# A change to a kernel

A Trainium2 kernel in raw Bass. Each change is traced through the code before it is run; then its result is given, and at the end why.

## The kernel

This version passes the check below. Parts that the changes do not touch are left out, as marked.

~~~python
from contextlib import ExitStack
import concourse.bass as bass
from concourse import mybir
F32 = mybir.dt.float32
F32R = mybir.dt.float32r
BF16 = mybir.dt.bfloat16
ACT = mybir.ActivationFunctionType
ALU = mybir.AluOpType
AX_X = mybir.AxisListType.X
P = 128
BATCH, SEQ, HID = 4, 256, 256
KC = HID // P
NT = SEQ // P
HEADS, KV, HD = 16, 4, 128
UNITS = HEADS // 2
EXPERTS, INNER, SHARED, TOP_K = 16, 176, 704, 4
CHUNKS = -(-(EXPERTS * INNER + SHARED) // P)
EXPERT_CHUNKS = EXPERTS * INNER // P
# ... lines 19 to 26 left out
HALF = BATCH * SEQ // 2
RAW = 4
SPLITS = 10
LOOKAHEAD = 3
SHARED_CHUNKS = CHUNKS - EXPERT_CHUNKS
TOKEN_TILES = BATCH * NT
REGION = BATCH * SEQ
TILES = TOP_K * BATCH * SEQ // P + EXPERTS - 1
BLOCKS = EXPERTS * REGION // P + EXPERTS
ROW = 276
AT_COEF = HID
AT_TOKEN = HID + EXPERTS
GU = 2 * INNER
HALF_INNER = INNER // 2
# ... lines 41 to 47 stand in the diff
def build(nc, x_d, wq_d, wk_d, wv_d, wo_d, gate_d, up_d, down_d, c_d, wmod_d,
          cos_d, sin_d, ident_d, causal_d, select_d, out_d):
    with ExitStack() as ctx:
        def sb(name, shape, dt):
            return ctx.enter_context(nc.sbuf_tensor(name, shape, dt))
        def sem(name):
            return ctx.enter_context(nc.semaphore(name))
        def at(scope, name, shape, dt):
            return scope.enter_context(nc.sbuf_tensor(name, shape, dt))
        xs = sb("xs", [P, BATCH, NT, HID], F32)
        gb = sb("gb", [P, BATCH, HID], F32)
# ... lines 59 to 78 left out
        probs20 = sb("probs20", [P, NT, EXPERTS + 4], F32)
        top8 = sb("top8", [P, NT, 8], F32)
        left20 = sb("left20", [P, NT, EXPERTS + 4], F32)
        chosen = sb("chosen", [P, NT, EXPERTS], BF16)
        so_far = sb("so_far", [P, EXPERTS], BF16)
        order = sb("order", [P, NT, EXPERTS], F32)
        nth = sb("nth", [P, NT, EXPERTS], F32)
# ... lines 86 to 92 stand in the diff
        ends = sb("ends", [P, EXPERTS], F32)
        past = sb("past", [P, EXPERTS], F32)
        past_tiles = sb("past_tiles", [P, EXPERTS], F32)
        at_tile = sb("at_tile", [P, 6], F32)
        table = sb("table", [1, 2, P], I32)
        zeros = sb("zeros", [P, EXPERTS], F32)
        ints = sb("ints", [P, 96], I32)
        nums = sb("nums", [P, 96], F32)
        token = sb("token", [P, TOKEN_TILES], I32)
        csel = sb("csel", [P, 4], F32)
        chosen_coef = sb("chosen_coef", [P, 2, EXPERTS], F32)
        ids = sb("ids", [P, IDS], I32)
        of_expert, of_nth, of_step, of_tile, of_tiles = nums[:, 0:16], nums[:, 16:20], nums[:, 20:27], nums[:, 27:28], nums[:, 32:32 + TILES]
        with ExitStack() as scope:
            wo = at(scope, "wo", [P, 2, HEADS, HID], F32R)
            v = at(scope, "v", [P, 2, NT, KV * HD], F32R)
            qT = at(scope, "qT", [P, 2, 2, 2, SEQ], F32R)
            kT = at(scope, "kT", [P, 2, 2, SEQ], F32R)
            pT = at(scope, "pT", [P, 2, 2 * SEQ + 2 * P], F32R)
            oT = at(scope, "oT", [P, 2, 2, SEQ], F32R)
            spare = at(scope, "spare", [P, 1024], F32)
            kwork = at(scope, "kwork", [P, 512], F32)
            cosT = at(scope, "cosT", [P, SEQ], F32)
            sinT = at(scope, "sinT", [P, SEQ], F32)
            hbuf = at(scope, "hbuf", [P, KC, SEQ], F32)
            z = at(scope, "z", [P, NT, HID], F32)
            ybuf = at(scope, "ybuf", [P, NT, HID], F32)
# ... lines 120 to 122 left out
            wv = at(scope, "wv", [P, 2, KC, KV * HD], F32R)
            hT = at(scope, "hT", [P, 2, KC, BATCH * SEQ], F32R)
            ga = at(scope, "ga", [P, BATCH, HID], F32)
# ... lines 126 to 134 stand in the diff
                ones = at(inner, "ones", [P, P], F32)
                gw = at(inner, "gw", [P, 2, KC, GW], F32R)
                gw_raw = at(inner, "gw_raw", [P, KC, GW], F32)
                cT = at(inner, "cT", [P, KC, BATCH], F32)
                ce = at(inner, "ce", [P, 3, KC, BATCH], F32)
                gate_cols = at(inner, "gate_cols", [P, BATCH, 2, KC], F32)
                gate_sign = at(inner, "gate_sign", [P, BATCH, 2, KC], F32)
        with ExitStack() as scope:
            at(scope, "below_shared", [P, EXPERTS // 2 * W_EXPERT], F32)
            at(scope, "below_act", [P, 3584 - 4 * HALF], F32)
            on_act = at(scope, "on_act", [P, 2, 2, HALF], F32)
            sgu = at(scope, "sgu", [P, SHARED_CHUNKS, 2, KC, 2, P], F32R)
            sdn = at(scope, "sdn", [P, SHARED_CHUNKS, 2, HID], F32R)
            sact = at(scope, "sact", [P, 2, 2, HALF], F32R)
        with ExitStack() as scope:
            w_all = at(scope, "w_all", [P, EXPERTS, W_EXPERT], F32R)
            act_of = at(scope, "act_of", [P, 2, INNER], F32)
            at(scope, "above_act_of", [P, 512 - 2 * INNER], F32)
            out_of = at(scope, "out_of", [P, 4, HID], F32)
            xT = at(scope, "xT", [P, 2, 2, KC, P], F32R)
            with ExitStack() as inner:
                past_free = at(inner, "past_free", [P, TILES, EXPERTS + 1], BF16)
            aT = at(scope, "aT", [P, 2, 2, 2, P], F32R)
            x_of_tile = at(scope, "x_of_tile", [P, 3, ROW], F32)
            one_of = at(scope, "one_of", [P, TILES, EXPERTS], BF16)
            silu_of_tile = at(scope, "silu_of_tile", [P, 2, INNER], F32)
        with ExitStack() as scope:
            summed = at(scope, "summed", [P, SUMS, BATCH, NT, HID], F32)
        shared_add = out_of[:, :, :].rearrange("p (r t) n -> p r t n", r=2)
        w_gu = w_all[:, :, 0:W_GU].rearrange("p e (s c g n) -> p e s c g n", s=2, c=KC, g=2)
        w_dn = w_all[:, :, W_GU:W_EXPERT].rearrange("p e (s k n) -> p e s k n", s=2, k=2)
# ... lines 166 to 170 left out
        wmod = [work[:, 0:KC * 2 * HID].rearrange("p (c n) -> p c n", c=KC), wmod_rest]
        silu = [on_act[:, r, 0, :] for r in range(2)]
        prod = [on_act[:, r, 1, :] for r in range(2)]
        x_rows = nc.dram_tensor("x_rows", (BLOCKS * P, ROW), F32).ap()
        sums_d = [nc.dram_tensor(f"sums{i}", (REGION + P, HID), F32).ap() for i in range(SUMS)]
# ... lines 176 to 193 left out
        yt_ps = [bank[i][:, 0:HID] for i in (6, 7)]
        in_c, in_mod, in_mod_rest, in_x, in_x_rest, in_rope, in_ident, in_causal, in_gw = (sem(n) for n in (
            "in_c", "in_mod", "in_mod_rest", "in_x", "in_x_rest", "in_rope", "in_ident", "in_causal", "in_gw"))
        raw_in = [sem(f"raw_in{i}") for i in range(RAW)]
        c_step, mod_cols, cols_out, gates_step, diag_ok, mod_rows, rows_out = (sem(n) for n in (
            "c_step", "mod_cols", "cols_out", "gates_step", "diag_ok", "mod_rows", "rows_out"))
        consts, half_ok = sem("consts"), sem("half_ok")
        hi_split, dve_lo, pool_lo, gw_split = (sem(n) for n in ("hi_split", "dve_lo", "pool_lo", "gw_split"))
        ln_step, rstd_ok, z_ok, zT_ok, h_ok, h_hi, h_lo = (sem(n) for n in (
            "ln_step", "rstd_ok", "z_ok", "zT_ok", "h_ok", "h_hi", "h_lo"))
        q_ok, q_rot, q_cos, q_sin, q_add, q_hi, q_lo = (sem(n) for n in (
            "q_ok", "q_rot", "q_cos", "q_sin", "q_add", "q_hi", "q_lo"))
        k_ok, k_rot, k_cos, k_sin, k_add, k_hi, k_lo = (sem(n) for n in (
            "k_ok", "k_rot", "k_cos", "k_sin", "k_add", "k_hi", "k_lo"))
        v_ok, v_hi, v_lo = (sem(n) for n in ("v_ok", "v_hi", "v_lo"))
        s_ok, max_ok, exp_ok, rsum_ok, norm_ok = (sem(n) for n in ("s_ok", "max_ok", "exp_ok", "rsum_ok", "norm_ok"))
        pT_ok, pT_hi, pT_lo, o_ok, o_hi, o_lo = (sem(n) for n in ("pT_ok", "pT_hi", "pT_lo", "o_ok", "o_hi", "o_lo"))
# ... lines 211 to 218 stand in the diff
            "g_ok", "u_ok", "silu_ok", "prod_ok", "a_hi", "a_lo", "down_ok"))
        fin_ok, fin_added = sem("fin_ok"), sem("fin_added")
        x_in = [sem(f"x_in{i}") for i in range(3)]
# ... lines 222 to 228 stand in the diff
        wv_v = wv_d.rearrange("(c p) n -> p c n", p=P)
        wo_v = wo_d.rearrange("(h p) n -> p h n", p=P)
        x_v = x_d.rearrange("b (t p) n -> p b t n", p=P)
# ... lines 232 to 241 left out
        SHARED_AT = SPLITS
        SHARED_ORDER = [EXPERT_CHUNKS + n for n in (0, 1, 2, 3, 5, 4)]
        EXPERTS_AT = SHARED_AT + SHARED_CHUNKS
        HALF_OF_EXPERTS = (("dn", 0), ("gu", 0, 2), ("gu", 2, 2), ("dn", 2), ("gu", 4, 2),
                           ("dn", 4), ("gu", 6, 2), ("gu", 8, 2), ("dn", 6), ("gu", 10, 1))
        expert_pieces = [(kind, first + half * (EXPERTS // 2 if kind == "dn" else EXPERT_CHUNKS // 2), *n)
                         for half in range(2) for kind, first, *n in HALF_OF_EXPERTS]
        PIECES = EXPERTS_AT + len(expert_pieces)
        SECOND_HALF_AT = EXPERTS_AT + len(HALF_OF_EXPERTS)
        LAST_OF_FIRST_AT = EXPERTS_AT + 7
        def gu_parts(first, n):
            parts, f = [], first * P
            while f < (first + n) * P:
                end = min((first + n) * P, (f // P + 1) * P, (f // INNER + 1) * INNER)
                parts.append((f // INNER, f % INNER, f // P - first, f % P, end - f))
                f = end
            return parts
        def piece_with(e):
            at = {}
            for i, (kind, first, *n) in enumerate(expert_pieces):
                holds = [first, first + 1] if kind == "dn" else [part[0] for part in gu_parts(first, n[0])]
# ... lines 263 to 270 stand in the diff
            engine.wait_ge(dve_lo, i + 1 - len([j for j in BY_POOL if j <= i]))
        def raw_piece(i):
            return raw[:, i % RAW, :].rearrange("p (c n) -> p c n", c=splits[i][2])
        def loads_of(i):
            return 2 if SHARED_AT <= i < EXPERTS_AT else 1
# ... lines 276 to 283 left out
        def gu_piece(i):
            return raw[:, i % RAW, :].rearrange("p (c k g n) -> p c k g n", k=KC, g=2, n=P)
        def dn_piece(i):
            return raw[0:HALF_INNER, i % RAW, :].rearrange("p (e k n) -> p e k n", e=2, k=2)
# ... lines 288 to 299 left out
        def _(sp):
            wmod_v = wmod_d.rearrange("(c p) n -> p c n", p=P)
            sp.dma_start(cT[:, :, :], c_d.rearrange("p (c b) -> p c b", c=KC)).then_inc(in_c, 16)
            sp.dma_start(wmod[0], wmod_v[:, :, 0:2 * HID]).then_inc(in_mod, 16)
            sp.dma_start(xs[:, 0], x_v[:, 0]).then_inc(in_x, 16)
            sp.dma_start(ident[:, :], ident_d).then_inc(in_ident, 16)
            for i in range(2):
                sp.dma_start(raw_piece(i), splits[i][0]).then_inc(raw_in[i], 16)
            sp.dma_start(cosT[:, :], cos_d).then_inc(in_rope, 16)
            sp.dma_start(sinT[:, :], sin_d).then_inc(in_rope, 16)
            sp.dma_start(xs[:, 1:BATCH], x_v[:, 1:BATCH]).then_inc(in_x_rest, 16)
            for i in range(2, RAW):
                sp.dma_start(raw_piece(i), splits[i][0]).then_inc(raw_in[i], 16)
            sp.dma_start(causal[:, :, :], causal_d.rearrange("p (j n) -> p j n", j=2)).then_inc(in_causal, 16)
            sp.dma_start(wmod[1][:, :, :], wmod_v[:, :, 2 * HID:6 * HID]).then_inc(in_mod_rest, 16)
            sp.dma_start(gw_raw[:, :, :], gate_d.rearrange("(c p) n -> p c n", p=P)).then_inc(in_gw, 16)
            for i in range(RAW, SPLITS):
                wait_split(sp, i - RAW)
                sp.dma_start(raw_piece(i), splits[i][0]).then_inc(raw_in[i % RAW], 16)
            sp.wait_ge(blank_ok, 2)
            for s in range(SUMS):
                sp.dma_start(sums_d[s].rearrange("(k p) n -> p k n", p=P),
                             blank[:, 0:HID].unsqueeze(1).to_broadcast([P, REGION // P + 1, HID])).then_inc(sums_zero, 16)
            for k in range(0, BLOCKS, BLOCKS // 4):
                sp.dma_start(x_rows[k * P:(k + BLOCKS // 4) * P, :].rearrange("(k p) n -> p k n", p=P),
                             blank[:, :].unsqueeze(1).to_broadcast([P, BLOCKS // 4, ROW])).then_inc(rows_zero, 16)
            for i in range(SHARED_AT, EXPERTS_AT):
                wait_split(sp, i - RAW)
                c = SHARED_ORDER[i - SHARED_AT]
                sp.dma_start(raw[:, i % RAW, 0:512], up_d[c]).then_inc(raw_in[i % RAW], 16)
                sp.dma_start(raw[:, i % RAW, 512:768], down_d[c]).then_inc(raw_in[i % RAW], 16)
            down_rows = down_d.rearrange("c p n -> (c p) n")
            def load_expert_piece(i):
                wait_split(sp, i - RAW)
                kind, first, *n = expert_pieces[i - EXPERTS_AT]
                if kind == "dn":
                    sp.dma_start(raw[0:HALF_INNER, i % RAW, :].rearrange("r (k n) -> r k n", n=HID),
                                 down_rows[first * INNER:(first + 2) * INNER, :].rearrange("(k r) n -> r k n", r=HALF_INNER)).then_inc(raw_in[i % RAW], 16)
                else:
                    sp.dma_start(raw[:, i % RAW, 0:n[0] * 512].rearrange("p (c n) -> p c n", n=512),
                                 up_d[first:first + n[0]].rearrange("c p n -> p c n")).then_inc(raw_in[i % RAW], 16)
# ... lines 341 to 347 stand in the diff
                    if t >= 3:
                        sp.wait_ge(xt_ok, t - 2)
                        sp.wait_ge(x_read, t - 2)
                    start = sp.snap(reg, min_val=0, max_val=(BLOCKS - 1) * P)
                    sp.dma_start(x_of_tile[:, t % 3, :], x_rows[bass.ds(start, P), :]).then_inc(x_in[t % 3], 16)
                    if 1 <= t < 1 + PIECES - SECOND_HALF_AT:
# ... lines 354 to 363 stand in the diff
                else:
                    sp.wait_ge(x2_of_last, 1)
                sp.dma_start(out_v[:, b], xs[:, b]).then_inc(out_ok, 16)
            sp.wait_ge(out_ok, 16 * BATCH)
        @block.tensor
        def _(pe):
# ... lines 370 to 479 left out
            def rows_back(b, ps):
                pe.wait_ge(h_ok, norm2(b) + 1)
                to = ps[:, :].rearrange("p (t n) -> p t n", t=NT)
# ... lines 483 to 485 left out
                tr.then_inc(hb_ok, 1)
            def ranks(b):
                pe.wait_ge(chosen_ok, b + 1)
                pe.wait_ge(so_far_ok, b + 1)
                nc.tensor.matmul(rank_ps, ones_bf[:, :], so_far[:, :].unsqueeze(1).to_broadcast([P, NT, EXPERTS]), start=True, stop=False, skip_group_check=True)
                nc.tensor.matmul(rank_ps, earlier[:, :], chosen[:, :, :], start=False, stop=False, skip_group_check=True)
                nc.tensor.matmul(rank_ps[:, 1, :], ones_bf[:, :], chosen[:, 0, :], start=False, stop=True, skip_group_check=True).then_inc(rank_ok, 1)
            def totals():
                pe.wait_ge(so_far_ok, BATCH + 1)
                pe.wait_ge(rank_out, BATCH)
# ... lines 496 to 501 left out
            def gate_or_up(s, i):
                n, half = s % SHARED_CHUNKS, s // SHARED_CHUNKS
                ps, ready = ((g_ps, g_ok), (u_ps, u_ok))[i]
                if half == 0:
                    wait_split(pe, SHARED_AT + n)
# ... lines 507 to 603 left out
            def batch(b, first, last):
                for p in range(UNITS):
# ... lines 606 to 623 left out
                    if not first:
# ... lines 625 to 633 left out
                        if p == 7:
                            pe.wait_ge(row_ok, b)
# ... lines 636 to 643 left out
                    if ahead < UNITS or not last:
# ... lines 645 to 649 left out
                        if ap % 2 == 0:
# ... lines 651 to 654 left out
                            else:
                                pe.wait_ge(*{3: (h_ok, norm2(b - 1) + 1), 5: (rexp_ok, b), 7: (rank_out, b)}[p])
# ... lines 657 to 695 left out
            pe.wait_ge(rank_out, b)
# ... lines 697 to 753 left out
        def _(act):
            nc.scalar.preload_act_table(ACT.Exp)
            def h_split(l, b):
                act.wait_ge(h_ok, l + 1)
                nc.scalar.activation(hT[:, 0, :, b * SEQ:(b + 1) * SEQ], h_of(l)[:, :, :], ACT.Copy).then_inc(h_hi, 1)
            def split_hi(i):
                act.wait_ge(raw_in[i % RAW], raw_landed(i))
                if i < SHARED_AT:
                    to = nc.scalar.activation(splits[i][1][:, 0], raw_piece(i), ACT.Copy)
                elif i < EXPERTS_AT:
# ... lines 764 to 766 left out
                    to = nc.scalar.activation(sdn[:, n, 0, :], raw[:, i % RAW, 512:768], ACT.Copy)
                else:
# ... lines 769 to 776 left out
                    if kind == "dn":
                        to = nc.scalar.activation(w_dn[0:HALF_INNER, first:first + 2, 0], dn_piece(i), ACT.Copy)
                    else:
                        for e, off, c, col, m in gu_parts(first, n[0]):
                            to = nc.scalar.activation(w_gu[:, e, 0, :, :, off:off + m], gu_piece(i)[:, c, :, :, col:col + m], ACT.Copy)
                to.then_inc(hi_split, 1)
            def rotate_q(b, p):
# ... lines 784 to 788 left out
                nc.scalar.activation(rot[64:128, r], q_ps[0:64, :, :], ACT.Copy).then_inc(q_rot, 1)
            def rotate_k(b, g):
# ... lines 791 to 795 left out
                nc.scalar.activation(krot[64:128, :], misc[0:64, 0:SEQ], ACT.Copy).then_inc(k_rot, 1)
# ... lines 797 to 809 left out
            def pT_split(b, p):
# ... lines 811 to 814 left out
                nc.scalar.activation(pT[:, 0, 0:2 * SEQ], bank[4][:, :], ACT.Copy).then_inc(pT_hi, 1)
                nc.scalar.activation(pT[:, 0, 2 * SEQ:], bank[5][:, 0:2 * P], ACT.Copy).then_inc(pT_hi, 1)
            def o_split(b, p):
# ... lines 818 to 821 left out
                nc.scalar.activation(oT[:, 0], o_ps[:, :, :], ACT.Copy).then_inc(o_hi, 1)
            def v_split(b, t):
# ... lines 824 to 826 left out
                nc.scalar.activation(v[:, 0, t, :], misc[:, :], ACT.Copy).then_inc(v_hi, 1)
# ... lines 828 to 833 left out
            def rows_copy(b):
                act.wait_ge(mod_rows, b + 1)
                nc.scalar.activation(ga[:, b, :], misc[:, 0:HID], ACT.Copy)
# ... lines 837 to 845 stand in the diff
            split_hi(1)
            h_split(0, 0)
            split_hi(2)
# ... lines 849 to 909 left out
            def act_hi(s):
# ... lines 911 to 914 left out
                nc.scalar.activation(sact[rows, r, 0, :], prod[r][rows], ACT.Copy).then_inc(a_hi, 1)
            def x_split(t):
# ... lines 917 to 919 left out
                nc.scalar.activation(xT[:, t % 2, 0], xt_ps[t % 2], ACT.Copy).then_inc(x_hi, 1)
# ... lines 921 to 925 left out
            def act_of_split(t):
# ... lines 927 to 929 left out
                nc.scalar.activation(aT[0:HALF_INNER, t % 2, 0], at_ps[t % 2][0:HALF_INNER], ACT.Copy).then_inc(at_hi, 1)
            def expert_out(t):
# ... lines 932 to 934 left out
                else:
                    act.wait_ge(sum_in[(t - 4) % SUMS], 16 * ((t - 4) // SUMS + 1))
                nc.scalar.activation(out_of[:, t % 4, :], yt_ps[t % 2], ACT.Copy).then_inc(out_of_ok, 1)
# ... lines 938 to 977 left out
        def _(dve):
            def norm_stats(n, at, rows):
# ... lines 980 to 990 left out
                nc.vector.tensor_tensor(ve[:, at], mv[:, at, :, 1], ve[:, at], ALU.add).then_inc(ln_step, 1)
# ... lines 992 to 1001 left out
            def modulate(l, b, shift):
# ... lines 1003 to 1005 left out
                if l == norm2(b) and b > 0:
                    dve.wait_ge(hb_ok, b)
                zT = misc[:, :].rearrange("p (c n) -> p c n", c=KC)
                for c in range(KC):
                    i = nc.vector.tensor_scalar(h_of(l)[:, c, :], zT[:, c, :], modc[:, shift + 1, c, b:b + 1],
                                                modc[:, shift, c, b:b + 1], ALU.mult, ALU.add)
                i.then_inc(h_ok, 1)
            def h_rest(l, b):
                dve.wait_ge(h_hi, l + 1)
                at = slice(b * SEQ, (b + 1) * SEQ)
                nc.vector.tensor_tensor(hT[:, 1, :, at], h_of(l)[:, :, :], hT[:, 0, :, at].bitcast(F32), ALU.subtract).then_inc(h_lo, 1)
            def split_lo(i):
                dve.wait_ge(hi_split, i + 1)
# ... lines 1019 to 1027 stand in the diff
                if not (b == 0 and p < 2):
                    dve.wait_ge(q_add, u - 1)
                nc.vector.tensor_tensor(qcos[:, r], q_ps[:, :, :], cosT[:, :].unsqueeze(1).to_broadcast([P, 2, SEQ]), ALU.mult).then_inc(q_cos, 1)
            def k_times_cos(b, g):
# ... lines 1032 to 1035 left out
                nc.vector.tensor_tensor(kcos, misc[:, 0:SEQ], cosT[:, :], ALU.mult).then_inc(k_cos, 1)
            def q_split(b, p):
# ... lines 1038 to 1043 left out
                nc.vector.tensor_tensor(qT[:, r, 1], rot[:, r], qT[:, r, 0].bitcast(F32), ALU.subtract).then_inc(q_lo, 1)
            def k_split(b, g):
# ... lines 1046 to 1051 left out
                nc.vector.tensor_tensor(kT[:, r, 1, :], krot, kT[:, r, 0, :].bitcast(F32), ALU.subtract).then_inc(k_lo, 1)
# ... lines 1053 to 1059 left out
            def reciprocals(b, p):
# ... lines 1061 to 1065 left out
                nc.vector.reciprocal(rsum[:, r, :, 1:3], sums[:, r, :, 1:2].to_broadcast([P, 2, 2])).then_inc(rsum_ok, 1)
# ... lines 1067 to 1072 left out
            def o_rest(b, p):
                u = UNITS * b + p
                dve.wait_ge(o_hi, u + 1)
                nc.vector.tensor_tensor(oT[:, 1], o_ps[:, :, :], oT[:, 0].bitcast(F32), ALU.subtract).then_inc(o_lo, 1)
            def v_rest(b, t):
                dve.wait_ge(v_hi, NT * b + t + 1)
                nc.vector.tensor_tensor(v[:, 1, t, :], misc[:, :], v[:, 0, t, :].bitcast(F32), ALU.subtract).then_inc(v_lo, 1)
            def clamp_gates():
                dve.wait_ge(mod_cols, 3)
                for j in range(2):
                    nc.vector.tensor_scalar(modc[:, 2 + j], mod_ps[1][:, j], float(j), None, ALU.add)
# ... lines 1084 to 1088 left out
                nc.vector.tensor_scalar(sign, sign, -1.0, None, ALU.add).then_inc(gates_step, 1)
                dve.wait_ge(gates_step, 2)
                nc.vector.tensor_tensor(g, g, sign, ALU.mult).then_inc(gates_step, 1)
                dve.wait_ge(gates_step, 3)
                nc.vector.scalar_tensor_tensor(g, g, 0.25, sign, ALU.max, ALU.mult).then_inc(gates_step, 1)
# ... lines 1094 to 1100 stand in the diff
                dve.wait_ge(blank_ok, 1)
                nc.vector.tensor_copy(blank[:, AT_TOKEN:AT_TOKEN + 1].bitcast(I32), ints[:, 28:29]).then_inc(blank_ok, 1)
                dve.wait_ge(in_causal, 16)
                nc.vector.tensor_scalar(earlier[:, :], causal[:, 0, :], 0.0, None, ALU.is_lt)
            def gate_y(b):
# ... lines 1106 to 1108 left out
                by = ga[:, b, :].unsqueeze(1).to_broadcast([P, NT, HID])
                nc.vector.tensor_tensor(ybuf[:, :, :], y_ps[:, :, :], by, ALU.mult).then_inc(y_read, 1)
            def logits_out(b):
# ... lines 1112 to 1114 left out
                nc.vector.tensor_copy(lt[0:GW, :], misc[0:GW, 0:SEQ]).then_inc(lt_out, 1)
# ... lines 1116 to 1127 left out
            def routing(b):
# ... lines 1129 to 1131 left out
                for t in range(NT):
                    i = nc.vector.tensor_scalar(probs20[:, t, 0:EXPERTS], rexp[:, t, :], rtot[:, 1, t:t + 1], None, ALU.mult)
                after_it(i)
                nc.vector.tensor_scalar(sg[:, 1], sg[:, 0], 1.0, None, ALU.add)
                for t in range(NT):
                    i = nc.vector.max(top8[:, t, :], probs20[:, t, 0:EXPERTS])
                after_it(i)
                after_it(nc.vector.memset(top8[:, :, TOP_K:8], SENTINEL))
                nc.vector.reciprocal(sig[:, b, :].unsqueeze(2), sg[:, 1])
                for t in range(NT):
                    i = nc.vector.match_replace(left20[:, t, :], top8[:, t, :], probs20[:, t, :], -1.0)
                after_it(i)
# ... lines 1144 to 1154 stand in the diff
                for t in range(NT):
                    i = nc.vector.tensor_tensor_scan(order[:, t, :], chosen[:, t, :], zeros[:, :], 0.0, ALU.add, ALU.add)
                after_it(i)
                after_it(nc.vector.tensor_tensor(nth[:, :, :], order[:, :, :], chosen[:, :, :], ALU.mult))
                after_it(nc.vector.tensor_tensor(pick[:, :, :, :], nth[:, :, :].unsqueeze(2).to_broadcast([P, NT, TOP_K, EXPERTS]),
                                                 of_nth.unsqueeze(1).unsqueeze(3).to_broadcast([P, NT, TOP_K, EXPERTS]), ALU.is_equal))
            def ranks_out(b):
                dve.wait_ge(rank_ok, b + 1)
                nc.vector.tensor_tensor(place[:, :, :], rank_ps, of_expert.unsqueeze(1).to_broadcast([P, NT, EXPERTS]), ALU.add).then_inc(rank_out, 1)
            def slots(b):
                after_it = counter(slot_step, SLOT_STEPS * b + 3)
                dve.wait_ge(rank_out, b + 1)
# ... lines 1167 to 1173 stand in the diff
            def table_of_tiles():
                after_it = counter(table_step, 0)
                s16, tb, rel = at_tile[:, 0:1], at_tile[:, 1:2], at_tile[:, 2:3]
                dve.wait_ge(count_ok, 1)
                after_it(nc.vector.tensor_tensor(over[:, :, :], count_ps.unsqueeze(2).to_broadcast([P, EXPERTS, 7]),
                                                 of_step.unsqueeze(1).to_broadcast([P, EXPERTS, 7]), ALU.is_gt))
                after_it(nc.vector.tensor_reduce(counts[:, :], over[:, :, :], AX_X, ALU.add))
                after_it(nc.vector.tensor_scalar(n_tiles[:, :], counts[:, :], 1.0, None, ALU.add))
                after_it(nc.vector.tensor_tensor_scan(ends[:, :], n_tiles[:, :], zeros[:, :], 0.0, ALU.add, ALU.add))
                after_it(nc.vector.tensor_scalar(past[:, :], ends[:, :], of_tile, None, ALU.is_le))
                nc.vector.tensor_reduce(s16, past[:, :], AX_X, ALU.add)
                after_it(nc.vector.tensor_tensor(past_tiles[:, :], past[:, :], n_tiles[:, :], ALU.mult))
                after_it(nc.vector.tensor_reduce(tb, past_tiles[:, :], AX_X, ALU.add))
                nc.vector.tensor_scalar(at_tile[:, 4:5], s16, float(EXPERTS - 1), None, ALU.min)
                after_it(nc.vector.scalar_tensor_tensor(rel, s16, float(REGION // P), tb, ALU.mult, ALU.subtract))
                nc.vector.tensor_scalar(at_tile[:, 5:6], rel, of_tile, float(P), ALU.add, ALU.mult).then_inc(at_tile_ok, 1)
            def table_out():
                dve.wait_ge(tableT_ok, 1)
                nc.vector.tensor_copy(table[:, :, :], misc[0:1, P:3 * P].rearrange("p (j n) -> p j n", j=2)).then_inc(table_ok, 1)
# ... lines 1193 to 1209 left out
            def act_rest(s):
                r, rows = s % 2, rows_of(s)
                dve.wait_ge(a_hi, s + 1)
                nc.vector.tensor_tensor(sact[rows, r, 1, :], prod[r][rows], sact[rows, r, 0, :].bitcast(F32), ALU.subtract).then_inc(a_lo, 1)
# ... lines 1214 to 1220 left out
            def take_row(t):
                dve.wait_ge(x_in[t % 3], 16 * (t // 3 + 1))
                if t >= IDS:
                    dve.wait_ge(sum_in[t % SUMS], 16 * ((t - IDS) // SUMS + 1))
# ... lines 1225 to 1227 left out
            def x_rest(t):
                dve.wait_ge(x_hi, t + 1)
                nc.vector.tensor_tensor(xT[:, t % 2, 1], xt_ps[t % 2], xT[:, t % 2, 0].bitcast(F32), ALU.subtract).then_inc(x_lo, 1)
# ... lines 1231 to 1237 left out
            def act_of_rest(t):
                dve.wait_ge(at_hi, t + 1)
                nc.vector.tensor_tensor(aT[0:HALF_INNER, t % 2, 1], at_ps[t % 2][0:HALF_INNER], aT[0:HALF_INNER, t % 2, 0].bitcast(F32), ALU.subtract).then_inc(at_lo, 1)
# ... lines 1241 to 1244 left out
            nc.vector.memset(so_far[:, :], 0.0).then_inc(so_far_ok, 1)
            dve.wait_ge(c_step, 1)
            nc.vector.tensor_scalar(ce[:, 1], ce[:, 0], 1.0, None, ALU.add).then_inc(c_step, 1)
# ... lines 1248 to 1383 left out
            shared_out(0)
            ranks_out(b)
            slots(b)
# ... lines 1387 to 1407 stand in the diff
            x_rest(1)
            shared_out(2)
            shared_out(3)
            expert_act(0)
            for i in range(TILES):
                if i + 2 < TILES:
                    take_row(i + 2)
                    x_rest(i + 2)
# ... lines 1416 to 1429 stand in the diff
            def power(n, at):
                pool.wait_ge(ln_step, 3 * n + 3)
                if not (isinstance(n, int) and n <= stats2(0)):
                    pool.wait_ge(z_ok, norm2(n - 3) + 1)
                nc.gpsimd.tensor_tensor(rstd[:, at], ve[:, at], neg_half[:, at], ALU.pow).then_inc(rstd_ok, 1)
            def split_lo(i):
                pool.wait_ge(hi_split, i + 1)
                if i < SHARED_AT:
                    to = nc.gpsimd.tensor_tensor(splits[i][1][:, 1], raw_piece(i), splits[i][1][:, 0].bitcast(F32), ALU.subtract)
                elif i < EXPERTS_AT:
                    n = i - SHARED_AT
                    gu, dn = [at.rearrange("p k g n -> p (k g n)") for at in (sgu[:, n, 0], sgu[:, n, 1])], sdn[:, n]
                    nc.gpsimd.tensor_tensor(gu[1], raw[:, i % RAW, 0:512], gu[0].bitcast(F32), ALU.subtract)
                    to = nc.gpsimd.tensor_tensor(dn[:, 1, :], raw[:, i % RAW, 512:768], dn[:, 0, :].bitcast(F32), ALU.subtract)
                else:
                    kind, first, n = expert_pieces[i - EXPERTS_AT]
                    for e, off, c, col, m in gu_parts(first, n):
                        to = nc.gpsimd.tensor_tensor(w_gu[:, e, 1, :, :, off:off + m], gu_piece(i)[:, c, :, :, col:col + m],
                                                     w_gu[:, e, 0, :, :, off:off + m].bitcast(F32), ALU.subtract)
                to.then_inc(pool_lo, 1)
            def q_rope(b, p):
                u, r = UNITS * b + p, p % 2
                pool.wait_ge(q_rot, u + 1)
                nc.gpsimd.tensor_tensor(rot[:, r], rot[:, r], sinT[:, :].unsqueeze(1).to_broadcast([P, 2, SEQ]), ALU.mult).then_inc(q_sin, 1)
                pool.wait_ge(q_sin, u + 1)
                pool.wait_ge(q_cos, u + 1)
                nc.gpsimd.tensor_tensor(rot[:, r], rot[:, r], qcos[:, r], ALU.add).then_inc(q_add, 1)
            def k_rope(b, g):
# ... lines 1458 to 1462 left out
                nc.gpsimd.tensor_tensor(krot, krot, kcos, ALU.add).then_inc(k_add, 1)
            def norm_probs(b, p):
# ... lines 1465 to 1467 left out
                by = rsum[:, r].rearrange("p h k -> p (h k)").unsqueeze(2).to_broadcast([P, 6, P])
                nc.gpsimd.tensor_tensor(e, e, by, ALU.mult).then_inc(norm_ok, 1)
            def add_x(b):
                pool.wait_ge(y_read, b + 1)
                nc.gpsimd.tensor_tensor(xs[:, b], xs[:, b], ybuf[:, :, :], ALU.add).then_inc(x1_ok, 1)
            def gate_diagonals(b):
# ... lines 1474 to 1477 left out
                nc.gpsimd.tensor_tensor(ybuf[:, :, :].rearrange("p t (c n) -> p (t c) n", c=KC), ident[:, :].unsqueeze(1).to_broadcast([P, 2 * KC, P]),
                                        gate_cols[:, b].rearrange("p j k -> p (j k)").unsqueeze(2).to_broadcast([P, 2 * KC, P]), ALU.mult).then_inc(diag_ok, 1)
            def scatter(b, t, k):
                pool.wait_ge(row_ok, b + 1)
# ... lines 1482 to 1488 stand in the diff
            def add_rows(t):
                pool.wait_ge(out_of_ok, t + 1)
                pool.wait_ge(x_read, t + 1)
                if t < SUMS:
                    pool.wait_ge(sums_zero, 16 * SUMS)
                else:
                    pool.wait_ge(sum_in[t % SUMS], 16 * (t // SUMS))
                nc.gpsimd.indirect_dma_start(sums_d[t % SUMS][:, :], bass.IndirectOffsetOnAxis(ids[:, t % IDS:t % IDS + 1], 0),
                                             out_of[:, t % 4, :], None, compute_op=ALU.add).then_inc(sum_in[t % SUMS], 16)
# ... lines 1498 to 1504 left out
            nc.gpsimd.iota(token[:, :], [[P, TOKEN_TILES]], 0, 1).then_inc(int_ok, 1)
# ... lines 1506 to 1516 left out
            def batch(b, first, last):
                for p in range(UNITS):
# ... lines 1519 to 1539 left out
                    if last and p >= 4:
                        split_lo(SHARED_AT + p - 4)
                    if first and p == 0:
                        split_lo(5)
# ... lines 1544 to 1546 left out
            add_x(b)
            power(stats2(b), OF_NORM2)
            split_lo(SHARED_AT + 4)
            split_lo(SHARED_AT + 5)
# ... lines 1551 to 1578 stand in the diff
    inv = f(1.0) / np.power(f(10000.0), np.arange(0, HD, 2, dtype=f) / f(HD)).astype(f)
    ang = np.arange(SEQ, dtype=f)[None, :] * inv[:, None]
    root = f(HD ** -0.25)
    cos = np.concatenate([np.cos(ang), np.cos(ang)]) * root
# ... lines 1583 to 1588 left out
    return cos.astype(f), sin.astype(f), np.eye(P, dtype=f), causal.astype(f), select
# ... lines 1590 to 1625 left out
~~~

## The check

Each version is built for the chip and then run in the instruction-level simulator with its race detector on. The run must end, and the outputs must be finite and agree with the reference within bounds. A version can fail by a data race, a semaphore race, a deadlock, NaN or inf, wrong values, a read of memory that it has not written, or a refusal by the build. The simulator fills memory that was never written with NaN and refuses most reads of bytes that still belong to an earlier tile. The race detector takes semaphore waits and drains, with what follows from them, as order. Queue order serves between TensorE's matmuls and transposes, except in the row-tile case below; on another engine it does not order a compute instruction's write after an earlier compute instruction's read, whatever the distance. It also counts as data races, when nothing orders them, two engines on one PSUM bank and 32-partition quadrant, reads included; two matmuls from different row tiles of one tiling mode into one bank and quadrant; and two Pool instructions in which different Q7 cores both read or both write the same 16 partitions, the cores being counted from each operand's start partition. A wait on an engine's compute instruction covers its earlier compute instructions. Most reads of SBUF or PSUM bytes last written under another tensor's name are refused, padding included.

## Change 1, to the kernel above

~~~diff
--- before.py
+++ after.py
@@ -41,7 +41,7 @@
 W_GU = 2 * KC * GU
 W_DN = 2 * 2 * HID
 W_EXPERT = W_GU + W_DN
-SUMS = 2
+SUMS = 3
 IDS = 8
 I32 = mybir.dt.int32
 U32 = mybir.dt.uint32
@@ -86,7 +86,7 @@
         place = sb("place", [P, NT, EXPERTS], F32)
         pick = sb("pick", [P, NT, TOP_K, EXPERTS], F32)
         slot = sb("slot", [P, NT, TOP_K], F32)
-        slot_of = sb("slot_of", [P, NT, TOP_K], I32)
+        slot_of = sb("slot_of", [P, 2, NT, TOP_K], I32)
         counts = sb("counts", [P, EXPERTS], F32)
         over = sb("over", [P, EXPERTS, 7], F32)
         n_tiles = sb("n_tiles", [P, EXPERTS], F32)
@@ -126,9 +126,11 @@
             with ExitStack() as inner:
                 wmod_rest = at(inner, "wmod_rest", [P, KC, 4 * HID], F32)
             with ExitStack() as inner:
-                row = at(inner, "row", [P, NT, ROW], F32)
+                row = at(inner, "row", [P, 2, NT, ROW], F32)
                 hbuf2 = at(inner, "hbuf2", [P, KC, SEQ], F32)
                 lt = at(inner, "lt", [P, SEQ], F32)
+            with ExitStack() as inner:
+                at(inner, "first_row", [P, NT * ROW], F32)
                 blank = at(inner, "blank", [P, ROW], F32)
             with ExitStack() as inner:
                 at(inner, "above_rows", [P, 2048], F32)
@@ -211,8 +213,9 @@
         d_ok, y_read, x1_ok = (sem(n) for n in ("d_ok", "y_read", "x1_ok"))
         lt_ok, lt_out, l_ok, rmax_ok, rexp_ok, r_step = (sem(n) for n in ("lt_ok", "lt_out", "l_ok", "rmax_ok", "rexp_ok", "r_step"))
         int_ok, num_ok, blank_ok, rows_zero, sums_zero = (sem(n) for n in ("int_ok", "num_ok", "blank_ok", "rows_zero", "sums_zero"))
-        hb_ok, row_ok, chosen_ok, rank_ok, rank_out, slot_step, slot_ok, so_far_step, so_far_ok, rows_sent = (sem(n) for n in (
-            "hb_ok", "row_ok", "chosen_ok", "rank_ok", "rank_out", "slot_step", "slot_ok", "so_far_step", "so_far_ok", "rows_sent"))
+        hb_ok, row_ok, chosen_ok, rank_ok, rank_out, slot_step, slot_ok, so_far_step, so_far_ok = (sem(n) for n in (
+            "hb_ok", "row_ok", "chosen_ok", "rank_ok", "rank_out", "slot_step", "slot_ok", "so_far_step", "so_far_ok"))
+        rows_sent = [sem(f"rows_sent{i}") for i in range(2)]
         count_ok, table_step, at_tile_ok, tableT_ok, table_ok, one_of_step = (sem(n) for n in (
             "count_ok", "table_step", "at_tile_ok", "tableT_ok", "table_ok", "one_of_step"))
         g_ok, u_ok, silu_ok, prod_ok, a_hi, a_lo, down_ok = (sem(n) for n in (
@@ -222,7 +225,7 @@
         x_read, xt_ok, x_hi, x_lo, gu_ok, sl_ok, act_ok, at_ok, at_hi, at_lo, yt_ok, out_of_ok = (sem(n) for n in (
             "x_read", "xt_ok", "x_hi", "x_lo", "gu_ok", "sl_ok", "act_ok", "at_ok", "at_hi", "at_lo", "yt_ok", "out_of_ok"))
         sum_in = [sem(f"sum_in{i}") for i in range(SUMS)]
-        summed_in = [sem(f"summed_in{h}") for h in range(2)]
+        summed_in = [sem(f"summed_in{b}") for b in range(BATCH)]
         end_step, pool_step, x2_ok, x2_of_last, out_ok = (sem(n) for n in ("end_step", "pool_step", "x2_ok", "x2_of_last", "out_ok"))
         wq_v = wq_d.rearrange("(c p) n -> p c n", p=P)
         wk_v = wk_d.rearrange("(c p) n -> p c n", p=P)
@@ -263,8 +266,7 @@
                 for x in holds:
                     at[x] = EXPERTS_AT + i
             return at[e]
-        BY_POOL = tuple([1, 5, 9] + list(range(SHARED_AT, EXPERTS_AT))
-                        + [EXPERTS_AT + i for i, piece in enumerate(expert_pieces) if piece[0] == "gu"])
+        BY_POOL = tuple([1, 5, 9] + list(range(SHARED_AT, EXPERTS_AT)) + [EXPERTS_AT + 1, EXPERTS_AT + 2])
         def wait_split(engine, i):
             engine.wait_ge(hi_split, i + 1)
             engine.wait_ge(pool_lo, len([j for j in BY_POOL if j <= i]))
@@ -341,7 +343,8 @@
             for i in range(EXPERTS_AT, SECOND_HALF_AT):
                 load_expert_piece(i)
             sp.wait_ge(table_ok, 1)
-            sp.wait_ge(rows_sent, 16 * TOP_K * TOKEN_TILES)
+            for i in range(2):
+                sp.wait_ge(rows_sent[i], 16 * TOP_K * TOKEN_TILES // 2)
             with sp.register("row_of_tile") as reg:
                 for t in range(TILES):
                     sp.reg_load(reg, table[0:1, 1, t:t + 1])
@@ -354,10 +357,9 @@
                         load_expert_piece(SECOND_HALF_AT + t - 1)
             for s in range(SUMS):
                 sp.wait_ge(sum_in[s], 16 * ((TILES - s + SUMS - 1) // SUMS))
-            for h in range(2):
+            for b in (0, 3, 1, 2):
                 for s in range(SUMS):
-                    sp.dma_start(summed[:, s, 2 * h:2 * h + 2].rearrange("p b t n -> p (b t) n"),
-                                 sums_d[s][h * HALF:(h + 1) * HALF, :].rearrange("(k p) n -> p k n", p=P)).then_inc(summed_in[h], 16)
+                    sp.dma_start(summed[:, s, b], sums_d[s][b * SEQ:(b + 1) * SEQ, :].rearrange("(t p) n -> p t n", p=P)).then_inc(summed_in[b], 16)
             for b in range(BATCH):
                 if b < BATCH - 1:
                     sp.wait_ge(x2_ok, b + 1)
@@ -837,9 +839,12 @@
                 nc.scalar.activation(gb[:, b, :], misc[:, HID:2 * HID], ACT.Copy).then_inc(rows_out, 1)
             def row_evict(b, ps):
                 act.wait_ge(hb_ok, b + 1)
-                if b > 0:
-                    act.wait_ge(rows_sent, 16 * TOP_K * NT * b)
-                nc.scalar.activation(row[:, :, 0:HID], ps[:, :].rearrange("p (t n) -> p t n", t=NT), ACT.Copy).then_inc(row_ok, 1)
+                if b > 1:
+                    act.wait_ge(rows_sent[b % 2], 16 * TOP_K * NT * (b // 2))
+                if b == 1:
+                    act.wait_ge(rows_zero, 4 * 16)
+                    act.wait_ge(sums_zero, SUMS * 16)
+                nc.scalar.activation(row[:, b % 2, :, 0:HID], ps[:, :].rearrange("p (t n) -> p t n", t=NT), ACT.Copy).then_inc(row_ok, 1)
             act.wait_ge(in_c, 16)
             nc.scalar.activation(ce[:, 0], cT[:, :, :], ACT.Exp, scale=-1.0).then_inc(c_step, 1)
             split_hi(0)
@@ -1019,9 +1024,15 @@
                 if i < SHARED_AT:
                     nc.vector.tensor_tensor(splits[i][1][:, 1], raw_piece(i), splits[i][1][:, 0].bitcast(F32), ALU.subtract).then_inc(dve_lo, 1)
                 else:
-                    first = expert_pieces[i - EXPERTS_AT][1]
-                    at = w_dn[0:HALF_INNER, first:first + 2]
-                    nc.vector.tensor_tensor(at[:, :, 1], dn_piece(i), at[:, :, 0].bitcast(F32), ALU.subtract).then_inc(dve_lo, 1)
+                    kind, first, *n = expert_pieces[i - EXPERTS_AT]
+                    if kind == "dn":
+                        at = w_dn[0:HALF_INNER, first:first + 2]
+                        to = nc.vector.tensor_tensor(at[:, :, 1], dn_piece(i), at[:, :, 0].bitcast(F32), ALU.subtract)
+                    else:
+                        for e, off, c, col, m in gu_parts(first, n[0]):
+                            to = nc.vector.tensor_tensor(w_gu[:, e, 1, :, :, off:off + m], gu_piece(i)[:, c, :, :, col:col + m],
+                                                         w_gu[:, e, 0, :, :, off:off + m].bitcast(F32), ALU.subtract)
+                    to.then_inc(dve_lo, 1)
             def q_times_cos(b, p):
                 u, r = UNITS * b + p, p % 2
                 dve.wait_ge(q_rot, u + 1)
@@ -1094,7 +1105,6 @@
             def blanks():
                 dve.wait_ge(mod_cols, 3)
                 nc.vector.memset(lt[:, :], 0.0)
-                nc.vector.memset(row[:, :, AT_TOKEN:ROW], 0.0)
                 nc.vector.memset(blank[:, :], 0.0).then_inc(blank_ok, 1)
                 dve.wait_ge(int_ok, 7)
                 nc.vector.tensor_copy(nums[:, :], ints[:, :])
@@ -1144,11 +1154,14 @@
                 if b > 0:
                     dve.wait_ge(rank_ok, b)
                 nc.vector.tensor_scalar(chosen[:, :, :], left20[:, :, 0:EXPERTS], 0.0, None, ALU.is_lt).then_inc(chosen_ok, 1)
-                if b > 0:
-                    dve.wait_ge(rows_sent, 16 * TOP_K * NT * b)
-                nc.vector.scalar_tensor_tensor(row[:, :, AT_COEF:AT_COEF + EXPERTS], left20[:, :, 0:EXPERTS], 0.0, probs20[:, :, 0:EXPERTS],
+                if b > 1:
+                    dve.wait_ge(rows_sent[b % 2], 16 * TOP_K * NT * (b // 2))
+                if b == 1:
+                    dve.wait_ge(rows_zero, 4 * 16)
+                    dve.wait_ge(sums_zero, SUMS * 16)
+                nc.vector.scalar_tensor_tensor(row[:, b % 2, :, AT_COEF:AT_COEF + EXPERTS], left20[:, :, 0:EXPERTS], 0.0, probs20[:, :, 0:EXPERTS],
                                                ALU.is_lt, ALU.mult)
-                nc.vector.tensor_copy(row[:, :, AT_TOKEN:AT_TOKEN + 1].bitcast(I32), token[:, b * NT:(b + 1) * NT].unsqueeze(2))
+                nc.vector.tensor_copy(row[:, b % 2, :, AT_TOKEN:ROW].bitcast(I32), token[:, b * NT:(b + 1) * NT].unsqueeze(2).to_broadcast([P, NT, ROW - AT_TOKEN]))
             def nth_of_token(b):
                 after_it = counter(slot_step, SLOT_STEPS * b)
                 dve.wait_ge(chosen_ok, b + 1)
@@ -1167,7 +1180,7 @@
                 after_it(nc.vector.tensor_tensor(pick[:, :, :, :], pick[:, :, :, :],
                                                  place[:, :, :].unsqueeze(2).to_broadcast([P, NT, TOP_K, EXPERTS]), ALU.mult))
                 after_it(nc.vector.tensor_reduce(slot[:, :, :], pick[:, :, :, :], AX_X, ALU.add))
-                nc.vector.tensor_copy(slot_of[:, :, :], slot[:, :, :]).then_inc(slot_ok, 1)
+                nc.vector.tensor_copy(slot_of[:, b % 2, :, :], slot[:, :, :]).then_inc(slot_ok, 1)
                 nc.vector.tensor_tensor(so_far[:, :], so_far[:, :], chosen[:, 0, :], ALU.add).then_inc(so_far_step, 1)
                 dve.wait_ge(so_far_step, b + 1)
                 nc.vector.tensor_tensor(so_far[:, :], so_far[:, :], chosen[:, 1, :], ALU.add).then_inc(so_far_ok, 1)
@@ -1387,21 +1400,25 @@
             shared_out(1)
             product(7)
             act_rest(7)
-            split_lo(EXPERTS_AT)
+            table_of_tiles()
             product(8)
             act_rest(8)
-            table_of_tiles()
+            split_lo(EXPERTS_AT)
+            table_out()
             split_lo(EXPERTS_AT + 3)
             product(9)
             act_rest(9)
-            table_out()
             experts_of_tiles()
+            split_lo(EXPERTS_AT + 4)
             split_lo(EXPERTS_AT + 5)
             product(10)
             act_rest(10)
+            split_lo(EXPERTS_AT + 6)
             product(11)
             act_rest(11)
+            split_lo(EXPERTS_AT + 7)
             split_lo(EXPERTS_AT + 8)
+            split_lo(EXPERTS_AT + 9)
             take_row(0)
             x_rest(0)
             take_row(1)
@@ -1416,14 +1433,15 @@
                 if i + 1 < TILES:
                     expert_act(i + 1)
                 act_of_rest(i)
-                if SECOND_HALF_AT + i < PIECES and expert_pieces[SECOND_HALF_AT + i - EXPERTS_AT][0] == "dn":
+                if SECOND_HALF_AT + i < PIECES:
                     split_lo(SECOND_HALF_AT + i)
             for b in range(BATCH - 1):
-                dve.wait_ge(summed_in[b // 2], 16 * SUMS)
-                nc.vector.tensor_tensor(summed[:, 0, b], summed[:, 0, b], summed[:, 1, b], ALU.add).then_inc(end_step, 1)
-                dve.wait_ge(end_step, 2 * b + 1)
+                dve.wait_ge(summed_in[b], 16 * SUMS)
+                for s in range(1, SUMS):
+                    nc.vector.tensor_tensor(summed[:, 0, b], summed[:, 0, b], summed[:, s, b], ALU.add).then_inc(end_step, 1)
+                    dve.wait_ge(end_step, SUMS * b + s)
                 nc.vector.tensor_tensor(summed[:, 0, b], summed[:, 0, b], gb[:, b, :].unsqueeze(1).to_broadcast([P, NT, HID]), ALU.mult).then_inc(end_step, 1)
-                dve.wait_ge(end_step, 2 * b + 2)
+                dve.wait_ge(end_step, SUMS * (b + 1))
                 nc.vector.tensor_tensor(xs[:, b], summed[:, 0, b], xs[:, b], ALU.add).then_inc(x2_ok, 1)
         @block.gpsimd
         def _(pool):
@@ -1482,7 +1500,7 @@
                 pool.wait_ge(slot_ok, b + 1)
                 if b == 0:
                     pool.wait_ge(rows_zero, 4 * 16)
-                nc.gpsimd.indirect_dma_start(x_rows[:, :], bass.IndirectOffsetOnAxis(slot_of[:, t, k:k + 1], 0), row[:, t, :], None).then_inc(rows_sent, 16)
+                nc.gpsimd.indirect_dma_start(x_rows[:, :], bass.IndirectOffsetOnAxis(slot_of[:, b % 2, t, k:k + 1], 0), row[:, b % 2, t, :], None).then_inc(rows_sent[b % 2], 16)
             def add_shared(b):
                 pool.wait_ge(fin_ok, b + 1)
                 nc.gpsimd.tensor_tensor(xs[:, b], xs[:, b], shared_add[:, b % 2], ALU.add).then_inc(fin_added, 1)
@@ -1551,28 +1569,24 @@
             for t in range(NT):
                 for k in range(TOP_K):
                     scatter(b - 1, t, k)
-            split_lo(EXPERTS_AT + 1)
-            split_lo(EXPERTS_AT + 2)
             add_shared(0)
             for t in range(NT):
                 for k in range(TOP_K):
                     scatter(b, t, k)
             add_shared(1)
-            for i in (4, 6, 7, 9):
-                split_lo(EXPERTS_AT + i)
+            split_lo(EXPERTS_AT + 1)
+            split_lo(EXPERTS_AT + 2)
             add_shared(2)
             add_shared(3)
-            for i in range(TILES + 1):
-                if SECOND_HALF_AT + i < PIECES and expert_pieces[SECOND_HALF_AT + i - EXPERTS_AT][0] == "gu":
-                    split_lo(SECOND_HALF_AT + i)
-                if i > 0:
-                    add_rows(i - 1)
+            for t in range(TILES):
+                add_rows(t)
             b = BATCH - 1
-            pool.wait_ge(summed_in[1], 16 * SUMS)
-            nc.gpsimd.tensor_tensor(summed[:, 0, b], summed[:, 0, b], summed[:, 1, b], ALU.add).then_inc(pool_step, 1)
-            pool.wait_ge(pool_step, 1)
+            pool.wait_ge(summed_in[b], 16 * SUMS)
+            for s in range(1, SUMS):
+                nc.gpsimd.tensor_tensor(summed[:, 0, b], summed[:, 0, b], summed[:, s, b], ALU.add).then_inc(pool_step, 1)
+                pool.wait_ge(pool_step, s)
             nc.gpsimd.tensor_tensor(summed[:, 0, b], summed[:, 0, b], gb[:, b, :].unsqueeze(1).to_broadcast([P, NT, HID]), ALU.mult).then_inc(pool_step, 1)
-            pool.wait_ge(pool_step, 2)
+            pool.wait_ge(pool_step, SUMS)
             nc.gpsimd.tensor_tensor(xs[:, b], summed[:, 0, b], xs[:, b], ALU.add).then_inc(x2_of_last, 1)
 def _constants(np):
     f = np.float32
~~~

### Trace

**Step 1. The hunks.**
- `SUMS` 2→3: one more `sums_d` tensor and `sum_in` semaphore, and a larger `summed`.
- `slot_of` gains a batch-parity axis.
- `row` becomes `[P, 2, NT, ROW]`. `hbuf2` and `lt` move up, and `blank` moves into its own scope behind `first_row`.
- `rows_sent` becomes two semaphores, `summed_in` four.
- `BY_POOL` keeps only expert pieces 1 and 2.
- SP waits on both `rows_sent`. The final loads go per batch, order 0, 3, 1, 2.
- `row_evict` and `routing` wait on parity semaphores. For b = 1 they wait on `rows_zero` and `sums_zero`.
- DVE `split_lo` handles gu pieces.
- `blanks` loses the memset of the row tail. The token copy broadcasts over columns 272..275.
- DVE reorders `table_of_tiles` and `table_out`, and takes more splits.
- Final sums loop over `SUMS`, on DVE and Pool.
- Pool's scatters use parity, and its splits 1 and 2 move after `add_shared(1)`.

**Step 2. Split counts.** DVE now splits E+0, 3, 4, 5, 6, 7, 8, 9 (E = `EXPERTS_AT`), then all of the second half; Pool splits E+1 and E+2. Both run in increasing order, so `i + 1 - len(...)` for `dve_lo` matches. In the tile loop `SECOND_HALF_AT + i < PIECES` gives i = 0..9, ten pieces. Pool unpacks `kind, first, n`, and pieces 1 and 2 are gu triples. The counts hold.

**Step 3. Does the split order close a cycle?** Loading E+5 needs Pool's E+1, which follows `add_shared(1)`. That needs `fin_ok` of 2, and `shared_out(1)` sits on DVE before `split_lo(EXPERTS_AT)`. Pool's `scatter(3, ...)` needs `slots(3)`, earlier still. No cycle in the printed lines. Where PE transposes the table is not printed, so `table_out` before `product(9)` cannot be tested.

**Step 4. `blank` over `row[:, 1]`.** In floats from the row area, `first_row` is 0..552, `blank` 552..828 and `row[:, 1]` 552..1104. The zeroing DMAs read `blank`. Both b = 1 writers wait `rows_zero` ≥ 64 and `sums_zero` ≥ 48. SP issues 4 and 3 such DMAs, so those are full counts. `row[:, 1]` is written under its own name over 0..255, 256..271 and 272..275 before the scatter, so no stale name remains. Closed by those two waits.

**Step 5. Parity reuse of `row`.** b = 2 waits `rows_sent[0]` ≥ 16·4·2·1 = 128, the eight scatters of b = 0. b = 3 waits `rows_sent[1]` ≥ 128, those of b = 1. The full counts are 256 each, and SP waits for 16·4·8/2 = 256. `slot_of` of b = 2 is written after `routing(2)` waited in the same DVE stream. Sound.

**Step 6. Who lies under the larger `row` afterwards?** Offsets in floats from the scope base:
- `wo` 8192, `v` 2048, `qT` 2048, `kT` 1024, `pT` 1536, `oT` 1024, `spare` 1024, `kwork` 512, `cosT` and `sinT` 512, `hbuf`, `z` and `ybuf` 1536. The sum is 19456, exactly `below_shared` (8·2432).
- Lines 120 to 122 are unseen. `below_act` plus `on_act` is 3584, which suggests `work` at that size. `wq` of 2·2·2048 = 8192 and `wk` of 2048 would be the other two.
- Then `wv` ends at 35328, `hT` at 39424, `ga` at 40448, and `row` starts at 40448.

The third scope corroborates the guess. `w_all` is 16·2432 = 38912, and `act_of` with its pad brings it to 39424, where `hT` ends. `out_of` is 1024 floats and lands exactly on `ga`, up to 40448. The pad `512 - 2 * INNER` has a purpose only under this layout.

**Step 7. `past_free` against `row`.** `xT` takes 2·2·2·128 = 1024 floats, 40448..41472. `past_free` starts at 41472 and holds 47·17 bf16, 1598 bytes, to about 41872.
- Before: `row` was 40448..41000, so `past_free` met only `hbuf2`, `lt` and `blank`.
- After: `row` is 40448..41552. `row[:, 1, 1, :]` is 41276..41552, so its last 80 floats (columns 196..275: x values, coefficients, token) lie under the first 160 elements of `past_free`.

**Step 8. Is the last read of `row[:, 1]` ordered before the write of `past_free`?** The reads are `scatter(3, 1, k)`, indirect DMAs with `.then_inc(rows_sent[b % 2], 16)`. The Trainium skill's DMA page says only the full semaphore increment tells that a DMA is done. After batch 3 the only printed wait on `rows_sent[1]` ≥ 256 is on SP, before the row loads. DVE learns of it through `x_in`, in `take_row(0)`.

`past_free` belongs by name and shape to `experts_of_tiles()`, whose body (within 1193 to 1209) is unseen. It runs on DVE after `act_rest(9)`, well before `take_row(0)`. An unchanged line cannot hold `wait_ge(rows_sent, ...)`, since `rows_sent` is now a list. The old code needed no such wait, because the areas were disjoint.

**Step 9. Could another chain carry the order?** DVE's waits before that call lead to PE, ACT and Pool work of the shared expert and of the splits. `raw_in` of E+0 and E+3 comes from SP before its `rows_sent` waits. Pool issues the scatters and goes on to `add_shared(1)` without waiting for them. ACT's `row_evict(3)` waits only for 128, batch 1. Nothing printed carries completion of the batch 3 scatters to DVE, so the write and the DMA reads are unordered.

**Step 10. `ids` reuse with `SUMS` 3.** `take_row(8)` rewrites ids column 0, read by `add_rows(0)`, but waits `sum_in[2]` ≥ 16, which is `add_rows(2)`. `IDS` 8 was a multiple of 2 and is not one of 3. `take_row(10)` waits `sum_in[1]` ≥ 16, `add_rows(1)`, though column 2 belongs to `add_rows(2)`. `expert_out(4)` waits `sum_in[0]` ≥ 16 and `expert_out(6)` waits `sum_in[2]` ≥ 16, and ACT's later `at_hi` may carry that to DVE. The ACT order is unseen, so this stays only a possible second race.

**Step 11. The tail.** `summed` of 6144 floats lies over expert weights, loaded after all `sum_in` waits. `end_step` reaches 3b+1, 3b+2 and 3b+3, matching `SUMS * b + s` and `SUMS * (b + 1)`. Pool's steps 1, 2, 3 match. Each `summed_in[b]` gets 48. Accumulating DMAs into one `sums_d` are serialised by `sum_in[t % SUMS]` ≥ 16·(t//3). This holds.

**Step 12. Weighing.** The main finding is the DVE write of `past_free` over `row[:, 1, 1]` while the batch 3 scatters may still read it. It rests on a reconstructed layout that fits at three independent boundaries, and no wait covers it. The `ids` wait is weaker and would be the same class. The forecast is a data race in SBUF.

Verdict before the run: it fails with a data race (chance of passing: 13 in 100).

### Result

The version failed with a data race.

~~~text
RaceCondition: Single-core race (core 0)
WRITE(past_free) without proper synchronization with prior op READ(row) that updates rows_sent1 to 256, but this WRITE only waited on rows_sent1 >= 128. The prior op is SDMA packets on SWDGE queue 0 (qPoolDynamic) engines 0,1,2,3,4,5,6,7,8,9,10,11,12,13,14,15 (#31 on engine 0).
Prior Instruction I-10876 :  PL DMACopy out=[dt.float32@x_rows_set:[[276, 18432], [1, 276]]] in=[dt.float32@row_set+828:[[1104, 128], [1, 276]], dt.int32@slot_of_set+15:[[16, 128], [1, 1]], R[Pool_last_index_10874]] queue=qPoolDynamic mode=Copy oob_is_err=True cce_op=AluOpType.bypass single_packet=False ant_dge_precooked=False  update:S[rows_sent1]+=16
Current Instruction I-9683 : DVE Memset out=[dt.bfloat16@past_free_set:[[799, 128], [17, 47]]] mode=Const constant=16256 
~~~

## Trying a fix

Steps 7 to 9 found this fault. The WRITE is DVE's Memset of `past_free`; the READ is a scatter from `row_set+828`, slot column 15, hence b = 3, t = 1, k = 3. Its completion brings `rows_sent1` to 256, DVE knows only 128. Waiting for 256 before `experts_of_tiles()` supplies the order. Step 10's `ids` wait is changed too.

~~~diff
--- before.py
+++ after.py
@@ -1235,5 +1235,5 @@
                 dve.wait_ge(x_in[t % 3], 16 * (t // 3 + 1))
                 if t >= IDS:
-                    dve.wait_ge(sum_in[t % SUMS], 16 * ((t - IDS) // SUMS + 1))
+                    dve.wait_ge(sum_in[(t - IDS) % SUMS], 16 * ((t - IDS) // SUMS + 1))
                 nc.vector.tensor_copy(ids[:, t % IDS:t % IDS + 1], x_of_tile[:, t % 3, AT_TOKEN:AT_TOKEN + 1].bitcast(I32))
                 nc.vector.scalar_tensor_tensor(chosen_coef[:, t % 2, :], x_of_tile[:, t % 3, AT_COEF:AT_COEF + EXPERTS], 1.0, one_of[:, t, :], ALU.mult, ALU.mult,
@@ -1409,4 +1409,5 @@
             product(9)
             act_rest(9)
+            dve.wait_ge(rows_sent[1], 16 * TOP_K * TOKEN_TILES // 2)
             experts_of_tiles()
             split_lo(EXPERTS_AT + 4)
~~~

The count 256 is the total of `rows_sent[1]`, so all its scatters have landed before the memset. Pool issues them after `add_shared(0)`, which needs only `shared_out(0)`, earlier on DVE, so a cycle is unlikely. `take_row(t)` now waits for `add_rows(t - IDS)` itself. No space changes. What remains is a second fault in the unseen lines, such as a reader of the moved `hbuf2` or `lt`. Chance of passing: 83 in 100.

The patched version passed the check.

The run confirms the wait, though the patched version was not run on a chip. The wait cures the fault: the memset now follows the last read of `row[:, 1]`, and the address overlap stays. It gives up the freedom of DVE's later work to run beside the batch 3 scatters. The `ids` hunk matches each column's reader, but no run tested it alone. That `shared_out(0)` raises `fin_ok`, and that the memset stands in `experts_of_tiles()`, are inferences about left-out lines; the pass fits both. Of the scatters that `rows_sent[1]` counts, only those of batch 3 are issued after `add_shared(0)`; those of batch 1 come before it.

## Why change 1 failed

The deciding rule, from the Trainium skill's DMA page, is that a DMA is known to be finished only at its full semaphore count. In the passing kernel the addresses protected the pair: on the reconstructed layout `row` ended at 41000, below `past_free`. On a chip the memset could change a source row before it is sent, so harm is possible there (not run).

The trace in hindsight. The forecast of a data race was right. Steps 7 and 8 decided it: the new overlap and the missing wait. Step 6 rested on left-out lines and guessed sizes for `wq` and `wk`; the message confirms that the two buffers overlap, not the count of 80 floats. In step 7 the word "only" is false: on the same layout `wmod_rest`, 2048 floats from the base of `row`, also lay under `past_free` before the change. That does not touch the verdict. Step 8 took the unseen body of `experts_of_tiles()` to write `past_free` on DVE, and the message shows a DVE memset of it. Step 3 left the table's PE order open; the patched version keeps that order and passed, so it is no deadlock. The patch changed step 10's `ids` wait in the same run.

To carry over. When a buffer in an overlaid scope grows or moves, recompute its range against every tensor placed at those addresses, and for each new overlap find what orders the later access after the earlier conflicting ones, by engines and DMAs alike. Here that was a wait for the full count of the last DMA read.
